# A change to a kernel

A Trainium2 kernel in raw Bass. Each change is traced through the code before it is run; then its result is given, and at the end why.

## The inputs

The reference program's inputs, by name, type and shape:

~~~text
x: float32 [16, 256, 2048]
ctx_4096: float32 [16, 256, 2048]
L0_ffn_W: float32 [2048, 2048]
L0_ffn_b: float32 [2048]
L0_ffn_A: float32 [64, 2048]
L0_ffn_B: float32 [2048, 64]
L0_ffn_gate_w: float32 [4, 2048]
L0_ffn_gate_b: float32 [4]
L1_xattn_conv_w: float32 [1, 2, 7]
L1_xattn_bn_gamma: float32 [1]
L1_xattn_bn_beta: float32 [1]
L1_ffn_router_weight: float32 [64, 2048]
L1_ffn_router_bias: float32 [64]
L1_ffn_expert_bias: float32 [64, 2048]
~~~

## The kernel

This version passes the check below. Parts that the changes do not touch are left out, as marked.

~~~python
import math
import numpy as np
import concourse.bass as bass
from concourse import mybir
from concourse.alu_op_type import AluOpType as ALU
from contextlib import ExitStack
FP32 = mybir.dt.float32
FP16 = mybir.dt.float16
BF16 = mybir.dt.bfloat16
UINT8 = mybir.dt.uint8
ACT = mybir.ActivationFunctionType
AX = mybir.AxisListType
P = 128
# ... lines 14 to 46 left out
def counted(eng, n):
    return n if isinstance(n, int) else eng.snap(eng.to_reg(n))
def attention_phase(nc, x, ctx, xT, dft, x1, x1_sums, wT, w_split, w_sums):
    NB, L, D = x.shape
    TT = L // P
    CW = 512
    CH = D // CW
    CT = CW // P
# ... lines 55 to 58 left out
    NEG = -3.0e38
# ... lines 60 to 62 left out
    AFTER_LN, AFTER_S, AFTER_F, AFTER_C, AFTER_T, AFTER_I, AFTER_Q = 1, 2, 3, 4, 5, 6, 7
    stack = ExitStack()
    sb = lambda name, shape, dt=FP32: stack.enter_context(nc.sbuf_tensor(name, shape, dt))
    pb = lambda name, shape: stack.enter_context(nc.psum_tensor(name, shape, FP32))
    sems = []
    def sem(name):
        sems.append(nc.alloc_semaphore(name))
        return sems[-1]
    with stack:
# ... lines 72 to 89 left out
        top = [sb(f"top{i}", [P, CT, 16]) for i in range(2)]
# ... lines 91 to 101 left out
        mv = sb("mv", [P, TT, 2])
        std = sb("std", [P, TT])
# ... lines 104 to 197 left out
        def _(pool):
# ... lines 199 to 202 left out
            def step(it, k):
# ... lines 204 to 220 left out
                bb = (k - AFTER_I) // CH
                pool.dma_start(x1[bass.ds(it + bb // 2, 1), :, c * CT:(c + 1) * CT, bb % 2 * L:(bb % 2 + 1) * L].rearrange("a p j t -> p (a j) t"), xo[s][:]).then_inc(x1_out[s], 16)
            def sums_step(it, k):
# ... lines 224 to 227 left out
                s, c, bb = kk % 2, kk % CH, kk // CH
# ... lines 229 to 358 left out
        def _(act):
# ... lines 360 to 363 left out
            def step(it, k):
# ... lines 365 to 413 left out
                if h is not None:
# ... lines 415 to 418 left out
                    bb = 2 * it + kk // CH
# ... lines 420 to 547 left out
def ffn_phase(nc, x1, x1_sums, w_split, w_sums, loraT, bias, gateT, gate_b, ctxT, ident_d, xn3, rows3, masks, feat, keep, bad):
    NPAIR, _, KT, T = x1.shape
    L = T // 2
    D = KT * P
    OT = KT
# ... lines 553 to 556 left out
    QT = T // P
    LAG, RING = 2, 4
    WR = 2
    CR = 8
    NCH, CK = 4, KT // 4
    GT, GU = 4, 8
    NGRP = KT // GT
    MOVES = (1.0, 0.8, 0.6, 0.5, 0.4)
    COUNTS = len(MOVES) + 1
    WINDOW = 16
# ... lines 567 to 571 left out
    TOKENS_PER_STD = L * math.exp(-z * z / 2) / math.sqrt(2 * math.pi)
    AIM = 2.0 * (keep - WINDOW // 2) - L
    NEG = -3.0e38
    CHUNK_UNITS = 2 * CK
    UNITS = 2 * KT
    stack = ExitStack()
    sb = lambda name, shape, dt=FP32: stack.enter_context(nc.sbuf_tensor(name, shape, dt))
    sems = []
    def sem(name):
        sems.append(nc.alloc_semaphore(name))
        return sems[-1]
    with stack:
        xr = [sb(f"xr{i}", [P, KT, T]) for i in range(2)]
        xh, xl = sb("xh", [P, KT, T], FP16), sb("xl", [P, KT, T], FP16)
        sq = sb("sq", [P, CK, T])
        g32 = sq[:].rearrange("p k t -> p (k t)")[:, 0:KT * (R + NG)].rearrange("p (k r) -> p k r", k=KT)
# ... lines 588 to 603 stand in the diff
        gb = sb("gb", [P, NG])
        bcol = sb("bcol", [P, OT])
        ident = sb("ident2", [P, P])
        ones = sb("ones", [P, P])
        minus1 = sb("minus1", [P, 1], FP16)
# ... lines 609 to 627 stand in the diff
        w_in = [sem(f"w_in{i}") for i in range(WR)]
# ... lines 629 to 644 stand in the diff
        STATS2 = 8
        SUMS3 = {7: 0, 9: 1, 13: 2}
        def pairs(eng, pair, tail):
# ... lines 648 to 657 left out
        least = lambda i, n: not isinstance(i, int) or i >= n
        first = lambda i: not least(i, 1)
        is_last = lambda i: isinstance(i, int) and i == NPAIR - 1
        ended = lambda i: isinstance(i, int) and i == NPAIR
        def square_at(i, c):
            return NCH * i + c
        @block.sync
        def _(sp):
# ... lines 666 to 676 left out
            def pair(i, s, u):
                for o in range(OT):
# ... lines 679 to 681 left out
                    if o >= WR or not first(i):
                        sp.wait_ge(main_mm, OT * i + (o - WR + 1))
# ... lines 684 to 686 left out
        def _(pool):
            pool.memset(ones[:], 1.0).then_inc(k_set, 1)
            pool.memset(minus1[:], -1.0).then_inc(k_set, 1)
            pool.memset(eps[:, 0:1], EPS).then_inc(k_set, 1)
            pool.memset(eps[:, 1:2], EPS * W_SCALE ** 2).then_inc(k_set, 1)
# ... lines 692 to 697 stand in the diff
                load_ctx(0, n)
# ... lines 699 to 741 stand in the diff
                if not first(i) and o + 1 in NORM3:
                    centre3(i, s, NORM3[o + 1])
            def step(i, s, o):
# ... lines 745 to 760 stand in the diff
            def tail(i, s, u):
                for o in range(max(NORM3) + 1):
                    step(i, s, o)
# ... lines 764 to 766 left out
        def _(pe):
            pe.wait_ge(k_in, 80)
            pe.wait_ge(k_set, 4)
            pe.wait_ge(ws_in, 16)
            for c in range(OT // OG):
                pe.matmul(acc[c][0:R + 1, :], ones[:, 0:R + 1], xr[1][:, c, :], start=True, stop=True).then_inc(wsum_mm, 1)
            pe.wait_ge(g_lo, 1)
            for part_, g in enumerate((gh, gl)):
                for k in range(KT):
                    mm = pe.matmul(ps_g[0:1, 0:R + NG], minus1[:], g[:, k, :], start=part_ == 0 and k == 0, stop=part_ == 1 and k == KT - 1)
            mm.then_inc(gsum_mm, 1)
            def main(i, o):
# ... lines 779 to 785 stand in the diff
                        if k % CK == 0:
                            pe.wait_ge(hi_ok, NCH * i + k // CK + 1)
                        product(k, 0, xh, k == 0)
                        product(k, 1, xh, False)
                    for k in range(KT):
                        c = k // CK
                        if k % CK == 0 and c == POOL_LOW:
                            pe.wait_ge(low2_ok, i + 1)
                        elif k % CK == 0:
                            pe.wait_ge(lo_ok, (NCH - 1) * i + c + (c < POOL_LOW))
# ... lines 796 to 806 left out
            def stats(red, done):
                pe.matmul(ps_s[:], ones[:], red[:, 0, :], start=True, stop=True)
                pe.matmul(ps_q[:], ones[:], red[:, 1, :], start=True, stop=True).then_inc(done, 1)
            def stats2(i):
                if not first(i):
                    pe.wait_ge(arhs_ok, i)
                if least(i, 2):
                    pe.wait_ge(var3_ok, i - 1)
                    pe.wait_ge(mean3_ok, i - 1)
                pe.wait_ge(r_in, 16 * (i + 1))
# ... lines 817 to 823 stand in the diff
                pe.wait_ge(gsum_ok, 1)
                if not first(i):
                    pe.wait_ge(low_ok, 4 * i)
                for q in range(QT):
                    t = slice(q * P, (q + 1) * P)
# ... lines 829 to 831 left out
                    mm = pe.matmul(raw[:, q, :], mean2[0:1, t], gsum[:], start=False, stop=True)
# ... lines 833 to 837 left out
            def pair(i, s, u):
                for o in range(OT):
# ... lines 840 to 846 left out
                    if o == LAG:
# ... lines 848 to 851 left out
                        for q in range(QT):
                            mm = pe.transpose(ps_s[0:R, q * P:(q + 1) * P], low[:, q, :], ident[:])
                        mm.then_inc(low_t, 1)
                    if o == LAG + 1 and not first(i):
                        stats3(i)
                for o in range(OT - LAG - 1, OT):
                    correct(i, s, o)
            stats2(0)
            pe.wait_ge(aug_ok, OT // OG)
            pairs(pe, pair, lambda i, s, u: stats3(i))
# ... lines 862 to 868 stand in the diff
                    act.wait_ge(g_lo, 1)
                else:
                    act.wait_ge(part_ok, at)
                act.activation(sq[:], src[:, c * CK:(c + 1) * CK, :], ACT.Square).then_inc(sq_ok, 1)
            def high(i, s, n_in):
                if not first(i):
                    act.wait_ge(main_mm, OT * i)
# ... lines 876 to 888 left out
            def deviation3(i):
                act.wait_ge(var3_ok, i)
                if least(i, 2):
                    act.wait_ge(row_out, 32 * (i - 1))
                act.activation(s3[:], r3[:], ACT.Sqrt, bias=eps[:, 0:1]).then_inc(std3, 1)
            def sums(i, s, o):
                for n in range(4 * o, 4 * o + 4):
                    at = UNITS * (i - 1) + n
                    act.wait_ge(cmax_ok, at + 1)
# ... lines 898 to 918 stand in the diff
                act.dma_start(xn3[bass.ds(i - 1, 1), :, k, :].rearrange("a p k t -> p (a k) t"), xr[s][:, k, :]).then_inc(x_out[s][c], 16)
            def stores(i, s):
                act.wait_ge(mask_ok, 2 * KT * i)
                act.wait_ge(std3, i)
                act.dma_start(masks[bass.ds(i - 1, 1), :, :, :].rearrange("a p k t -> p (a k) t"), mk[s][:]).then_inc(m_out[s], 16)
                act.dma_start(rows3[0:1, bass.ds(i - 1, 1), :].rearrange("r a t -> r (a t)"), mean3[0:1, :]).then_inc(row_out, 16)
                act.dma_start(rows3[1:2, bass.ds(i - 1, 1), :].rearrange("r a t -> r (a t)"), s3[0:1, :]).then_inc(row_out, 16)
            def load_x1(i, s, u, c):
                if first(i):
# ... lines 928 to 942 left out
            def step(i, s, u, o):
                q, r = o // GT, o % GT
                if not first(i):
                    trail(i, 1 - s, o)
                if not is_last(i) and o - FEAT - 2 in range(0, 2 * NCH, 2):
                    load_x1(i, s, u, (o - FEAT - 2) // 2)
                if not is_last(i) and o == 12:
                    high(i + 1, 1 - s, 16 * (u + s + 1))
                if r:
                    count(i, q, 2 * r - 1)
# ... lines 953 to 960 stand in the diff
                    stores(i, 1 - s)
                if o in (4, 8, 12):
                    act.wait_ge(x2_ok, OT * i + o)
                    square(square_at(i, o // CK - 1), xr[s], o // CK - 1)
# ... lines 965 to 986 left out
            act.activation(gsum[:], ps_g[0:1, 0:R + NG], ACT.Copy).then_inc(gsum_ok, 1)
# ... lines 988 to 991 left out
        def _(dve):
            dve.wait_ge(k_in, 80)
            for c in range(OT // OG):
                dve.wait_ge(wsum_mm, c + 1)
# ... lines 996 to 1017 stand in the diff
                dve.wait_ge(mean_ok, i + 1)
                dve.tensor_tensor(msq[:], mean[:], mean[:], ALU.mult).then_inc(m_sq, 1)
                dve.wait_ge(m_sq, n + 1)
                dve.scalar_tensor_tensor(var[:], ps_q[:], 1.0 / D, msq[:], ALU.mult, ALU.subtract).then_inc(var_ok, 1)
            def low_parts(i, s):
                for c in range(NCH):
                    if c == POOL_LOW:
                        continue
                    k = slice(c * CK, (c + 1) * CK)
                    dve.wait_ge(hi_ok, NCH * i + c + 1)
                    dve.tensor_tensor(xl[:, k, :], xr[s][:, k, :], xh[:, k, :], ALU.subtract).then_inc(lo_ok, 1)
            def norm2(i, s):
                if not first(i):
                    dve.wait_ge(g_mm, i)
                    dve.wait_ge(arow_ok, i)
                variance(mean2, r2[s], st2_mm, mean2_ok, msq_ok, var2_ok, i, 0 if first(i) else 2 * i - 1)
            def scale2(i, s):
                dve.wait_ge(std2, i + 1)
                dve.reciprocal(r2[s][:], msq[:]).then_inc(r2_ok, 1)
            def means_row(i):
                if not first(i):
                    dve.wait_ge(out_mm, OT * i)
                dve.wait_ge(mean2_ok, i + 1)
                dve.tensor_copy(arhs[R:R + 1, :], mean2[R:R + 1, :]).then_inc(arow_ok, 1)
            def gates(i):
# ... lines 1043 to 1048 left out
                dve.tensor_tensor(sc[:], sc[:], gb[:].unsqueeze(1).broadcast_to([P, QT, NG]), ALU.add).then_inc(sc_ok, 1)
                dve.wait_ge(sc_ok, n + 2)
                dve.tensor_reduce(mx[:], sc[:], AX.X, ALU.max).then_inc(sc_ok, 1)
                dve.wait_ge(sc_ok, n + 3)
                dve.tensor_tensor(nb[:], sc[:], mx[:].unsqueeze(2).broadcast_to([P, QT, NG]), ALU.is_lt).then_inc(sc_ok, 1)
                dve.wait_ge(sc_ok, n + 4)
                for r in (1, 2):
                    dve.tensor_tensor(nb[:, :, r], nb[:, :, r], nb[:, :, r - 1], ALU.mult).then_inc(sc_ok, 1)
# ... lines 1057 to 1062 stand in the diff
                    dve.tensor_tensor(low[:, :, RANKS[r]:RANKS[r + 1]], raw[:, :, RANKS[r]:RANKS[r + 1]], nb[:, :, r:r + 1].broadcast_to([P, QT, w]), ALU.mult).then_inc(low_ok, 1)
            def moments(i, q):
                g = NGRP * i + q
                ctx = lambda c: ct[(GT * q + c // 2) % CR][:, (c % 2) * L:(c % 2 + 1) * L]
                n_bn = counted(dve, GU * (g + 1))
                for c in range(GU):
                    n = GT * q + c // 2
                    dve.wait_ge(c_in[n % CR], 16 * (KT // CR) * i + 16 * (n // CR + 1))
                    dve.bn_stats(st6[:, c, :], ctx(c)).then_inc(bn_ok, 1)
                dve.wait_ge(k_in, 80)
                dve.wait_ge(bn_ok, n_bn)
# ... lines 1074 to 1130 stand in the diff
                dve.wait_ge(bad_ok, 3 * i - 2)
                dve.tensor_reduce(wrong[:], kept[:], AX.X, ALU.max).then_inc(bad_ok, 1)
                dve.wait_ge(bad_ok, 3 * i - 1)
                dve.tensor_tensor(bad[:], bad[:], wrong[:], ALU.max).then_inc(bad_ok, 1)
                dve.wait_ge(bad_ok, 3 * i)
            def norm3(i):
                if least(i, 2):
                    dve.wait_ge(row_out, 32 * (i - 1))
                    dve.wait_ge(xn3_ok, NCH * (i - 1))
                variance(mean3, r3, st3_mm, mean3_ok, msq_ok, var3_ok, i - 1, 2 * i - (1 if ended(i) else 0))
                dve.wait_ge(std3, i)
                dve.reciprocal(r3[:], s3[:]).then_inc(r3_ok, 1)
            def features(i, s, n):
# ... lines 1144 to 1148 left out
                dve.wait_ge(k_in, 80)
                if n == 0 and least(i, 2):
                    dve.wait_ge(feat_ok, n_pairs)
                dve.wait_ge(x2_ok, n_x2)
                dve.wait_ge(xn3_ok, n_tile)
                dve.wait_ge(mask_ok, n_next)
                if n >= 4 or least(i, 2):
                    dve.wait_ge(csum_ok, n_used)
# ... lines 1157 to 1174 stand in the diff
                    for n in range(4 * (o - FEAT), 4 * (o - FEAT) + 4, 2):
                        features(i, s, n)
            def take(i, s, o):
                at = OT * i + o
# ... lines 1179 to 1189 stand in the diff
                    trail(i, 1 - s, u, o)
                if r == 0:
                    moments(i, q)
# ... lines 1193 to 1200 left out
                if 12 <= o < OT - 1:
                    take(i, s, o + 1)
                if not is_last(i) and o == 14:
# ... lines 1204 to 1224 stand in the diff
                for o in range(OT):
                    step(i, s, u, o)
            def tail(i, s, u):
# ... lines 1228 to 1234 stand in the diff
            scale2(0, 0)
            means_row(0)
            gates(0)
# ... lines 1238 to 1240 left out
def exact_masks_phase(nc, ctxT, xn3, masks, feat, bad, keep):
    NPAIR, _, KT, T = ctxT.shape
    L = T // 2
    NEG = -3.0e38
# ... lines 1245 to 1249 left out
    sb = lambda name, shape, dt=FP32: stack.enter_context(nc.sbuf_tensor(name, shape, dt))
    sems = []
    def sem(name):
        sems.append(nc.alloc_semaphore(name))
        return sems[-1]
    with stack:
# ... lines 1256 to 1260 left out
        top = sb("top_e", [P, 8])
        kept, other = sb("kept_e", [P, 2, L]), sb("other_e", [P, 2, L])
        four = sb("four_e", [P, 4, 2])
        any_bad = stack.enter_context(nc.psum_tensor("any_bad", [1, 1], FP32))
        ones_set, flag_mm, flag_ok, c_in, x_in, take_ok, mask_ok, stored, feat_ok, tile_ok = map(sem, (
# ... lines 1266 to 1291 left out
        def _(dve):
# ... lines 1293 to 1296 left out
            with dve.If(again > 0):
                with dve.Fori(0, NPAIR) as i, dve.Fori(0, KT) as n:
# ... lines 1299 to 1303 left out
                    for b in range(2):
                        t = slice(b * L, (b + 1) * L)
                        src = c[:, t]
                        for r in range(ROUNDS):
# ... lines 1308 to 1323 left out
                            src = left[:, t]
# ... lines 1325 to 1344 left out
def channel_gates_phase(nc, feat, conv_w, gamma, beta, shift_d, ident_d, att, keep, L):
    _, _, NB, J = feat.shape
    G = J // 2
    W = 2 * P
# ... lines 1349 to 1353 left out
    sb = lambda name, shape, dt=FP32: stack.enter_context(nc.sbuf_tensor(name, shape, dt))
    sem = lambda name: stack.enter_context(nc.semaphore(name))
    with stack:
# ... lines 1357 to 1420 left out
        def _(dve):
# ... lines 1422 to 1433 left out
            for tap in range(2 * TAPS):
                ch, k = tap // TAPS, tap % TAPS
                for c in range(2):
                    src, w = y[:, 2 * c + ch, k:k + W], cw[:, tap:tap + 1]
# ... lines 1438 to 1465 left out
def experts_phase(nc, xn3, rows3, masks, att, routerT, router_b, expert_b, tail_rows, ident_d, out):
    NPAIR, _, KT, T = xn3.shape
    L = T // 2
    D = KT * P
    QT = T // P
    E = routerT.shape[1]
    A = E + 2
    NCH = 4
    CK = KT // NCH
    TOP = 8
    RING = 4
    STEPS = 14 + 2 * QT
    stack = ExitStack()
    sb = lambda name, shape, dt=FP32: stack.enter_context(nc.sbuf_tensor(name, shape, dt))
    pb = lambda name, shape: stack.enter_context(nc.psum_tensor(name, shape, FP32))
    sem = lambda name: stack.enter_context(nc.semaphore(name))
    with stack:
        xr = [sb(f"x3_{i}", [P, KT, T]) for i in range(2)]
        mk = [sb(f"mk3_{i}", [P, KT, T], UINT8) for i in range(2)]
        m3 = [sb(f"m3_{i}", [P, T]) for i in range(2)]
        s3 = [sb(f"s3_{i}", [P, T]) for i in range(2)]
        gc = [sb(f"gc{i}", [P, CK, T]) for i in range(NCH)]
        sq = [sb(f"sq3_{i}", [P, CK, T]) for i in range(2)]
# ... lines 1489 to 1493 left out
        pick = sb("pick", [A, P])
# ... lines 1495 to 1498 left out
        mean, msq, r4 = sb("mean4", [P, QT]), sb("msq4", [P, QT]), sb("r4", [P, QT])
        mx, ws, rw = sb("mx4", [P, QT]), sb("ws4", [P, QT]), sb("rw4", [P, QT])
        lt, sc, lm = sb("lt", [P, QT, E]), sb("sc4", [P, QT, E]), sb("lm", [P, QT, E])
        top = sb("top4", [P, QT, TOP])
# ... lines 1503 to 1526 left out
        least = lambda i, n: not isinstance(i, int) or i >= n
# ... lines 1528 to 1807 left out
    NB, L, D = t["x"].shape
# ... lines 1809 to 1831 left out
    NB, L, D = x.shape
# ... lines 1833 to 1837 left out
    for row in range(P):
# ... lines 1839 to 1859 left out
    NB, L, D = arrays["x"].shape
# ... lines 1861 to 1865 left out
~~~

## The check

Each version is built for the chip and then run in the instruction-level simulator with its race detector on. The run must end, and the outputs must be finite and agree with the reference within bounds. A version can fail by a data race, a semaphore race, a deadlock, NaN or inf, wrong values, a read of memory that it has not written, or a refusal by the build. The simulator fills memory that was never written with NaN and refuses most reads of bytes that still belong to an earlier tile. The race detector takes semaphore waits and drains, with what follows from them, as order. Queue order serves between TensorE's matmuls and transposes, except in the row-tile case below; on another engine it does not order a compute instruction's write after an earlier compute instruction's read, whatever the distance. It also counts as data races, when nothing orders them, two engines on one PSUM bank and 32-partition quadrant, reads included; two matmuls from different row tiles of one tiling mode into one bank and quadrant; and two Pool instructions in which different Q7 cores both read or both write the same 16 partitions, the cores being counted from each operand's start partition. A wait on an engine's compute instruction covers its earlier compute instructions. Most reads of SBUF or PSUM bytes last written under another tensor's name are refused, padding included.

## Change 1, to the kernel above

~~~diff
--- before.py
+++ after.py
@@ -588,16 +588,16 @@
         ws = [sb(f"ws{i}", [P, KT, 2, P], FP16) for i in range(WR)]
         mk = [sb(f"mk{i}", [P, KT, T], UINT8) for i in range(2)]
         ct = [sb(f"ct{i}", [P, T]) for i in range(CR)]
-        cut = [sb(f"cut{i}", [P, 2, L]) for i in range(2)]
-        top = sb("top2", [P, 2, WINDOW])
-        rank, pick, vk = sb("rank", [P, WINDOW]), sb("pick_k", [P, 2, WINDOW]), sb("vk", [P, 2])
+        cut = sb("cut", [P, 2, L])
+        top = sb("top2", [P, GU, WINDOW])
+        rank, pick, vk = sb("rank", [P, WINDOW]), sb("pick_k", [P, GU, WINDOW]), sb("vk", [P, GU])
         st6, mv = sb("st6", [P, GU, 6]), sb("mv2", [P, GU, 2])
-        std, guess = sb("std_c", [P, GU]), [sb(f"minus_guess{i}", [P, GU]) for i in range(2)]
+        guess = [sb(f"minus_guess{i}", [P, GU]) for i in range(2)]
         slope, off = [sb(f"slope{i}", [P, GU]) for i in range(2)], sb("off", [P, GU])
         above = [sb(f"above{i}", [P, GU]) for i in range(2)]
-        limit, kth = [sb(f"limit{i}", [P, GU]) for i in range(2)], [sb(f"kth{i}", [P, GU]) for i in range(2)]
+        kth, half = [sb(f"kth{i}", [P, GU]) for i in range(2)], sb("keep_half", [P, 1])
         kept, wrong = sb("kept", [P, UNITS]), sb("wrong", [P, 1])
-        signs = [sb(f"signs{i}", [P, L], BF16) for i in range(2)]
+        signs, unused = sb("signs", [P, GT, T], BF16), [sb(f"unused{i}", [P, L], BF16) for i in range(2)]
         aug = sb("aug", [R + 1, OT * P])
         gh, gl = sb("gh", [P, KT, R + NG], FP16), sb("gl", [P, KT, R + NG], FP16)
         gsum = sb("gsum", [1, R + NG])
@@ -609,19 +609,16 @@
         eps = sb("eps2", [P, 2])
         red2, red3 = sb("red2", [P, 2, T]), sb("red3", [P, 2, T])
         mean2, r2, msq = sb("mean2", [P, T]), [sb(f"r2_{i}", [P, T]) for i in range(2)], sb("msq", [P, T])
-        part = msq
         mean3, s3, r3 = sb("mean3", [P, T]), sb("s3", [P, T]), sb("r3", [P, T])
-        ev = sb("ev", [P, T])
-        sf = [ev[:, b * L:(b + 1) * L] for b in range(2)]
         low = sb("low", [P, QT, R])
+        sf = [low[:].rearrange("p q r -> p (q r)"), sb("sf", [P, L])[:]]
         rc, mx = sb("rc", [P, QT]), sb("mx", [P, QT])
         sc, nb = sb("sc", [P, QT, NG]), sb("nb", [P, QT, NG])
         arhs = sb("arhs", [R + 1, T])
-        cf = [sb(f"cf{i}", [P, L]) for i in range(4)]
         fp = sb("feat_pair", [P, 4, 2, KT])
         acc = [stack.enter_context(nc.psum_tensor(f"acc{i}", [P, T], FP32)) for i in range(RING)]
         ps_s, ps_q, ps_g, ps_a = (stack.enter_context(nc.psum_tensor(n, [P, 512], FP32)) for n in ("ps_s", "ps_q", "ps_g", "ps_a"))
-        unread = ps_a[:].rearrange("p (h l) -> p h l", h=2)
+        cf = [ps_a[:, 0:L], ps_a[:, L:2 * L]] + [sb(f"cf{i}", [P, L])[:] for i in range(2)]
         raw = ps_g[:, 0:QT * (R + NG)].rearrange("p (q r) -> p q r", q=QT)
         rcol = ps_g[:, QT * (R + NG):QT * (R + NG) + QT]
         x_in = [[sem(f"x1_in{i}_{c}") for c in range(NCH)] for i in range(2)]
@@ -629,16 +626,17 @@
         c_in = [sem(f"c_in{i}") for i in range(CR)]
         x_out = [[sem(f"xn3_out{i}_{c}") for c in range(NCH)] for i in range(2)]
         m_out = [sem(f"mask_out{i}") for i in range(2)]
-        (k_in, ws_in, wsum_mm, aug_ok, r_in, k_set, g_hi, g_lo, gsum_mm, gsum_ok, hi_ok, lo_ok, low2_ok, sq_ok, part_ok, sum_ok, st2_mm, mean2_ok, msq_ok, var2_ok,
+        (k_in, ws_in, wsum_mm, aug_ok, r_in, k_set, g_hi, g_lo, gsum_mm, gsum_ok, hi_ok, lo_ok, low2_ok, sq_ok, part_ok, sum_ok, sqsum_ok, fold_ok, st2_mm, mean2_ok, msq_ok, var2_ok,
          std2, r2_ok, g_mm, rcol_mm, rc_ok, sc_ok, low_ok, low_t, arhs_ok, arow_ok, main_mm, out_mm, ev_ok, x2_ok,
          st3_mm, mean3_ok, var3_ok, std3, r3_ok, cent_ok, xn3_ok, cmax_ok, smax_ok, csum_ok, xsum_ok,
-         feat_ok, red_ok, row_out, bn_ok, mv_ok, std_ok, init_ok, guess_ok, off_ok, sign_ok, fin_ok, ind_ok, cut_ok, top_ok, kth_ok, mask_ok, bad_ok) = map(sem, (
-             "k2_in", "w_sums_in", "w_sums_mm", "aug_ok", "red2_in", "k2_set", "g_hi", "g_lo", "gsum_mm", "gsum_ok", "x_hi", "x_lo", "x_lo2", "sq_ok", "part_ok", "sum_ok", "st2_mm", "mean2_ok", "msq_ok", "var2_ok",
+         feat_ok, red3_ok, row_out, bn_ok, mv_ok, std_ok, guess_ok, off_ok, sign_ok, fin_ok, cut_ok, top_ok, kth_ok, mask_ok, bad_ok) = map(sem, (
+             "k2_in", "w_sums_in", "w_sums_mm", "aug_ok", "red2_in", "k2_set", "g_hi", "g_lo", "gsum_mm", "gsum_ok", "x_hi", "x_lo", "x_lo2", "sq_ok", "part_ok", "sum_ok", "sqsum_ok", "sq_fold", "st2_mm", "mean2_ok", "msq_ok", "var2_ok",
              "std2", "r2_ok", "g_mm", "rcol_mm", "rc_ok", "sc_ok", "low_ok", "low_t", "arhs_ok", "arow_ok", "main_mm", "out_mm", "ev_ok", "x2_ok",
              "st3_mm", "mean3_ok", "var3_ok", "std3", "r3_ok", "cent_ok", "xn3_ok", "cmax_ok", "smax_ok", "csum_ok", "xsum_ok",
-             "feat_ok", "red_ok", "row_out", "bn_ok", "mv_ok", "std_ok", "init_ok", "guess_ok", "off_ok", "sign_ok", "fin_ok", "ind_ok", "cut_ok", "top_ok", "kth_ok", "mask_ok", "bad_ok"))
+             "feat_ok", "red3_ok", "row_out", "bn_ok", "mv_ok", "std_ok", "guess_ok", "off_ok", "sign_ok", "fin_ok", "cut_ok", "top_ok", "kth_ok", "mask_ok", "bad_ok"))
         block = stack.enter_context(nc.Block())
         SC_STEPS = 6
+        SUM_ADDS = KT - 2
         NORM3 = {2 + 2 * c: c for c in range(NCH)}
         FEAT = 4
         POOL_LOW = 2
@@ -692,6 +690,7 @@
             pool.memset(bad[:], 0.0).then_inc(k_set, 1)
             for w in range(WINDOW):
                 pool.memset(rank[:, w:w + 1], w + 1.0).then_inc(k_set, 1)
+            pool.memset(half[:], keep - 0.5 * L).then_inc(k_set, 1)
             def load_ctx(i, n):
                 pool.dma_start(ct[n % CR][:], ctxT[bass.ds(i, 1), :, n, :].rearrange("a p t -> p (a t)")).then_inc(c_in[n % CR], 16)
             for n in range(CR):
@@ -699,43 +698,31 @@
             def centre3(i, s, c):
                 n_stats = counted(pool, i)
                 v = xr[s][:, c * CK:(c + 1) * CK, :]
-                pool.wait_ge(k_set, 5 + WINDOW)
+                pool.wait_ge(k_set, 6 + WINDOW)
                 pool.wait_ge(mean3_ok, n_stats)
                 pool.tensor_tensor(v, v, mean3[:].unsqueeze(1).broadcast_to([P, CK, T]), ALU.subtract).then_inc(cent_ok, 1)
             def scale3(i, s, c):
                 n_stats, n_cent = counted(pool, i), counted(pool, NCH * (i - 1) + c + 1)
                 v = xr[s][:, c * CK:(c + 1) * CK, :]
-                pool.wait_ge(k_set, 5 + WINDOW)
+                pool.wait_ge(k_set, 6 + WINDOW)
                 pool.wait_ge(r3_ok, n_stats)
                 pool.wait_ge(cent_ok, n_cent)
                 pool.tensor_tensor(v, v, r3[:].unsqueeze(1).broadcast_to([P, CK, T]), ALU.mult).then_inc(xn3_ok, 1)
             def low_part(i, s):
                 k = slice(POOL_LOW * CK, (POOL_LOW + 1) * CK)
                 n_hi = counted(pool, NCH * i + POOL_LOW + 1)
-                pool.wait_ge(k_set, 5 + WINDOW)
+                pool.wait_ge(k_set, 6 + WINDOW)
                 pool.wait_ge(hi_ok, n_hi)
                 pool.tensor_tensor(xl[:, k, :], xr[s][:, k, :], xh[:, k, :], ALU.subtract).then_inc(low2_ok, 1)
-            def cut_tile(i, o):
-                g, n = (o // GT - 1) % 2, (o - GT) % KT
-                at = KT * i + o - GT
-                n_fin, n_top, n_ind = counted(pool, 2 * (NGRP * i + o // GT)), counted(pool, 6 * (at - 1)), counted(pool, 2 * at + 2)
-                pool.wait_ge(k_set, 5 + WINDOW)
-                pool.wait_ge(fin_ok, n_fin)
-                if o >= GT + 2 or not first(i):
-                    pool.wait_ge(top_ok, n_top)
-                for bb in range(2):
-                    u = 2 * (n % GT) + bb
-                    pool.tensor_scalar(cut[n % 2][:, bb, :], ct[n % CR][:, bb * L:(bb + 1) * L], limit[g][:, u:u + 1], NEG, ALU.is_gt, ALU.mult).then_inc(ind_ok, 1)
-                pool.wait_ge(k_set, 5 + WINDOW)
-                pool.wait_ge(ind_ok, n_ind)
-                c = cut[n % 2][:].rearrange("p b t -> p (b t)")
-                pool.tensor_tensor(c, c, ct[n % CR][:], ALU.add).then_inc(cut_ok, 1)
             def load_next(i, o):
                 if not (o + GT >= KT and is_last(i)) and not ended(i):
-                    n_mask = counted(pool, 2 * (KT * i + o - GT + 1))
-                    pool.wait_ge(k_set, 5 + WINDOW)
-                    pool.wait_ge(mask_ok, n_mask)
-                    load_ctx(i + (o + GT) // KT, (o + GT) % KT)
+                    first_tile = o - o % GT
+                    for j in range(2):
+                        n = first_tile + 2 * (o % GT - 2) + j
+                        n_mask = counted(pool, 2 * (KT * i + n - GT + 1))
+                        pool.wait_ge(k_set, 6 + WINDOW)
+                        pool.wait_ge(mask_ok, n_mask)
+                        load_ctx(i + (n + GT) // KT, (n + GT) % KT)
             def norm3(i, s, o):
                 if not first(i) and o in NORM3:
                     scale3(i, s, NORM3[o])
@@ -745,16 +732,9 @@
                 masked = (o >= GT or not first(i)) and not (ended(i) and o >= GT)
                 if o == 12 and not is_last(i):
                     low_part(i + 1, 1 - s)
-                if masked and o % GT == 0:
-                    cut_tile(i, o)
-                if o % GT < GT - 1:
-                    if masked:
-                        cut_tile(i, o + 1)
-                    norm3(i, 1 - s, o)
-                if masked:
+                norm3(i, 1 - s, o)
+                if masked and o % GT >= 2:
                     load_next(i, o)
-                if o % GT == GT - 1:
-                    norm3(i, 1 - s, o)
             def pair(i, s, u):
                 for o in range(OT):
                     step(i, s, o)
@@ -779,7 +759,7 @@
                 b = o % RING
                 pe.wait_ge(w_in[o % WR], 16 * (OT // WR) * i + 16 * (o // WR + 1))
                 if o >= RING or not first(i):
-                    pe.wait_ge(ev_ok, OT * i + o - RING + 1)
+                    pe.wait_ge(x2_ok, OT * i + o - RING + 1)
                 product = lambda k, a, x, start: pe.matmul(acc[b][:], ws[o % WR][:, k, a, :], x[:, k, :], start=start, stop=False)
                 if o == 0:
                     for k in range(KT):
@@ -817,7 +797,8 @@
                 stats(red2, st2_mm)
             def stats3(i):
                 pe.wait_ge(arhs_ok, NPAIR if ended(i) else i + 1)
-                pe.wait_ge(sum_ok, 2 * square_at(i, 0))
+                pe.wait_ge(red3_ok, i)
+                pe.wait_ge(part_ok, NCH * i)
                 stats(red3, st3_mm)
             def gates(i, s):
                 pe.wait_ge(mean2_ok, i + 1)
@@ -862,7 +843,7 @@
         @block.scalar
         def _(act):
             act.wait_ge(k_in, 80)
-            act.wait_ge(k_set, 4)
+            act.wait_ge(k_set, 6 + WINDOW)
             act.activation(gh[:], g32, ACT.Copy, scale=W_SCALE).then_inc(g_hi, 1)
             def square(at, src, c):
                 if isinstance(at, int) and at == 0:
@@ -898,21 +879,28 @@
                     if n or least(i, 2):
                         act.wait_ge(csum_ok, at)
                         act.wait_ge(xsum_ok, at)
-                    act.activation(unread[:, 0, :], cf[n % 4][:], ACT.Copy, accum_out=fp[:, 1, n % 2, n // 2:n // 2 + 1]).then_inc(csum_ok, 1)
-                    act.activation(unread[:, 1, :], xr[s][:, n // 2, (n % 2) * L:(n % 2 + 1) * L], ACT.Copy, accum_out=fp[:, 3, n % 2, n // 2:n // 2 + 1]).then_inc(xsum_ok, 1)
+                    act.activation(unused[0][:], cf[n % 4], ACT.Copy, accum_out=fp[:, 1, n % 2, n // 2:n // 2 + 1]).then_inc(csum_ok, 1)
+                    act.activation(unused[1][:], xr[s][:, n // 2, (n % 2) * L:(n % 2 + 1) * L], ACT.Copy, accum_out=fp[:, 3, n % 2, n // 2:n // 2 + 1]).then_inc(xsum_ok, 1)
                 if o == KT // 2 - 1:
                     act.wait_ge(xsum_ok, UNITS * i)
                     act.wait_ge(smax_ok, UNITS * i)
                     act.activation(feat[:, :, bass.ds(2 * (i - 1), 2), :], fp[:], ACT.Copy).then_inc(feat_ok, 1)
             def count(i, q, n):
                 g = NGRP * i + q
+                if n == COUNTS - 1 and (not isinstance(g, int) or g >= 1):
+                    act.wait_ge(cut_ok, GT * g)
                 act.wait_ge(guess_ok, COUNTS * g + n + 1)
                 for u in range(GU):
                     at = GU * COUNTS * g + GU * n + u
-                    if not isinstance(at, int) or at >= 2:
+                    if n < COUNTS - 1 and (not isinstance(at, int) or at >= 2):
                         act.wait_ge(sign_ok, at - 1)
-                    k = GT * q + u // 2
-                    act.activation(signs[u % 2][:], ct[k % CR][:, (u % 2) * L:(u % 2 + 1) * L], ACT.Sign, bias=guess[q % 2][:, u:u + 1], accum_out=above[q % 2][:, u:u + 1]).then_inc(sign_ok, 1)
+                    k, t = GT * q + u // 2, slice((u % 2) * L, (u % 2 + 1) * L)
+                    act.activation(signs[:, u // 2, t] if n == COUNTS - 1 else unused[u % 2][:], ct[k % CR][:, t], ACT.Sign, bias=guess[q % 2][:, u:u + 1], accum_out=above[q % 2][:, u:u + 1]).then_inc(sign_ok, 1)
+                if n == COUNTS - 1:
+                    act.wait_ge(sign_ok, GU * COUNTS * (g + 1))
+                    if not isinstance(g, int) or g >= 2:
+                        act.wait_ge(kth_ok, 3 * (g - 1))
+                    act.activation(kth[q % 2][:], above[q % 2][:], ACT.Identity, bias=half[:], scale=-0.5).then_inc(fin_ok, 1)
             def store_x(i, s, c):
                 k = slice(c * CK, (c + 1) * CK)
                 act.wait_ge(xn3_ok, NCH * (i - 1) + c + 1)
@@ -953,8 +941,11 @@
                 if not first(i) and FEAT <= o < FEAT + KT // 2:
                     sums(i, 1 - s, o - FEAT)
                 if r == 0:
-                    act.wait_ge(mv_ok, GU * (NGRP * i + q + 1))
-                    act.activation(std[:], mv[:, :, 1], ACT.Sqrt).then_inc(std_ok, 1)
+                    g = NGRP * i + q
+                    if not isinstance(g, int) or g >= 2:
+                        act.wait_ge(off_ok, len(MOVES) * (g - 1))
+                    act.wait_ge(mv_ok, GU * (g + 1))
+                    act.activation(slope[q % 2][:], mv[:, :, 1], ACT.Sqrt, scale=(0.5 / TOKENS_PER_STD) ** 2).then_inc(std_ok, 1)
                 if r < 3:
                     count(i, q, 2 * r)
                 if o == 6 and not first(i):
@@ -996,22 +987,34 @@
                 dve.tensor_scalar(aug[R:R + 1, c * T:(c + 1) * T], acc[c][R:R + 1, :], -1.0, None, ALU.mult).then_inc(aug_ok, 1)
             dve.wait_ge(g_hi, 1)
             dve.scalar_tensor_tensor(gl[:], g32, W_SCALE, gh[:], ALU.mult, ALU.subtract).then_inc(g_lo, 1)
-            def chunk_sums(at, src, c, red):
-                if not isinstance(at, int) or at >= 1:
-                    dve.wait_ge(sum_ok, 2 * at)
-                dve.tensor_reduce(part[:], src[:, c * CK:(c + 1) * CK, :].rearrange("p k t -> p t k"), AX.X, ALU.add).then_inc(red_ok, 1)
-                for which in range(2):
-                    if which:
-                        dve.wait_ge(sq_ok, at + 1)
-                        dve.wait_ge(sum_ok, 2 * at + 1)
-                        dve.tensor_reduce(part[:], sq[:].rearrange("p k t -> p t k"), AX.X, ALU.add).then_inc(part_ok, 1)
-                        dve.wait_ge(part_ok, at + 1)
-                    else:
-                        dve.wait_ge(red_ok, at + 1)
-                    if c:
-                        dve.tensor_tensor(red[:, which, :], red[:, which, :], part[:], ALU.add).then_inc(sum_ok, 1)
-                    else:
-                        dve.tensor_copy(red[:, which, :], part[:]).then_inc(sum_ok, 1)
+            def chunk_sums(i, src, c):
+                at, k = NCH * i + c, c * CK
+                if c == 0:
+                    if least(i, 1):
+                        dve.wait_ge(st3_mm, i)
+                        dve.wait_ge(red3_ok, i)
+                    dve.tensor_tensor(red3[:, 0, :], src[:, 0, :], src[:, 1, :], ALU.add).then_inc(sum_ok, 1)
+                else:
+                    dve.wait_ge(sum_ok, SUM_ADDS * i + CK * c - 1)
+                    dve.tensor_tensor(red3[:, 0, :], red3[:, 0, :], src[:, k, :], ALU.add).then_inc(sum_ok, 1)
+                dve.wait_ge(sq_ok, at + 1)
+                dve.tensor_tensor(sq[:, 0:2, :], sq[:, 0:2, :], sq[:, 2:4, :], ALU.add).then_inc(fold_ok, 1)
+                if c:
+                    dve.wait_ge(sum_ok, SUM_ADDS * i + CK * c)
+                    dve.tensor_tensor(red3[:, 0, :], red3[:, 0, :], src[:, k + 1, :], ALU.add).then_inc(sum_ok, 1)
+                dve.wait_ge(fold_ok, at + 1)
+                if c == 0:
+                    dve.tensor_tensor(red3[:, 1, :], sq[:, 0, :], sq[:, 1, :], ALU.add).then_inc(part_ok, 1)
+                else:
+                    dve.wait_ge(part_ok, at)
+                    dve.tensor_tensor(red3[:, 1, :], red3[:, 1, :], sq[:, 0, :], ALU.add).then_inc(sqsum_ok, 1)
+                dve.wait_ge(sum_ok, SUM_ADDS * i + CK * c + 1)
+                dve.tensor_tensor(red3[:, 0, :], red3[:, 0, :], src[:, k + 2, :], ALU.add).then_inc(sum_ok, 1)
+                if c:
+                    dve.wait_ge(sqsum_ok, (NCH - 1) * i + c)
+                    dve.tensor_tensor(red3[:, 1, :], red3[:, 1, :], sq[:, 1, :], ALU.add).then_inc(part_ok, 1)
+                dve.wait_ge(sum_ok, SUM_ADDS * i + CK * c + 2)
+                dve.tensor_tensor(red3[:, 0, :], red3[:, 0, :], src[:, k + 3, :], ALU.add).then_inc(sum_ok if c < NCH - 1 else red3_ok, 1)
             def variance(mean, var, st, mean_ok, m_sq, var_ok, i, n):
                 dve.wait_ge(st, i + 1)
                 dve.tensor_scalar(mean[:], ps_s[:], 1.0 / D, None, ALU.mult).then_inc(mean_ok, 1)
@@ -1057,6 +1060,7 @@
                     dve.wait_ge(sc_ok, n + 4 + r)
                 if not first(i):
                     dve.wait_ge(low_t, i)
+                    dve.wait_ge(smax_ok, UNITS * (i - 1))
                 dve.tensor_copy(low[:, :, 0:RANKS[0]], raw[:, :, 0:RANKS[0]]).then_inc(low_ok, 1)
                 for r in range(3):
                     w = RANKS[r + 1] - RANKS[r]
@@ -1074,57 +1078,67 @@
                 for c in range(GU):
                     dve.bn_aggr(mv[:, c, :], st6[:, c, :]).then_inc(mv_ok, 1)
             def first_guess(i, q):
-                g = NGRP * i + q
-                dve.wait_ge(std_ok, g + 1)
-                dve.tensor_scalar(slope[q % 2][:], std[:], 0.5 / TOKENS_PER_STD, None, ALU.mult).then_inc(init_ok, 1)
-                dve.scalar_tensor_tensor(guess[q % 2][:], std[:], -z, mv[:, :, 0], ALU.mult, ALU.subtract).then_inc(guess_ok, 1)
+                dve.wait_ge(std_ok, NGRP * i + q + 1)
+                dve.scalar_tensor_tensor(guess[q % 2][:], slope[q % 2][:], -2.0 * z * TOKENS_PER_STD, mv[:, :, 0], ALU.mult, ALU.subtract).then_inc(guess_ok, 1)
             def move_guess(i, q, n):
                 g = NGRP * i + q
                 dve.wait_ge(sign_ok, GU * COUNTS * g + GU * (n + 1))
-                if n == 0:
-                    dve.wait_ge(init_ok, g + 1)
                 dve.scalar_tensor_tensor(off[:], above[q % 2][:], AIM, slope[q % 2][:], ALU.subtract, ALU.mult).then_inc(off_ok, 1)
                 dve.wait_ge(off_ok, len(MOVES) * g + n + 1)
                 dve.wait_ge(guess_ok, COUNTS * g + n + 1)
                 dve.scalar_tensor_tensor(guess[q % 2][:], off[:], -MOVES[n], guess[q % 2][:], ALU.mult, ALU.add).then_inc(guess_ok, 1)
-            def end_guess(i, q):
-                g = NGRP * i + q
-                dve.wait_ge(sign_ok, GU * COUNTS * (g + 1))
-                if not isinstance(g, int) or g >= 2:
-                    dve.wait_ge(cut_ok, GT * (g - 1))
-                dve.tensor_scalar(limit[q % 2][:], guess[q % 2][:], -1.0, None, ALU.mult).then_inc(fin_ok, 1)
-                dve.tensor_scalar(kth[q % 2][:], above[q % 2][:], -0.5, keep - 0.5 * L, ALU.mult, ALU.add).then_inc(fin_ok, 1)
-            def mask_tile(i, s, u, o):
-                at = KT * i + o - GT
-                n, g = (o - GT) % KT, (o // GT - 1) % 2
-                m = mk[s if o >= GT else 1 - s]
+            def select(i, o, j):
+                at = KT * i + o - o % GT - GT + j
+                n, g = (o - o % GT - GT + j) % KT, NGRP * i + o // GT - 1
                 n_cut, n_top = counted(dve, at + 1), counted(dve, 6 * at + 2)
-                n_rep, n_all = counted(dve, 6 * at + 4), counted(dve, 6 * at + 6)
+                n_rep = counted(dve, 6 * at + 4)
+                c = cut
+                if j == 0:
+                    dve.wait_ge(fin_ok, g + 1)
+                    if not isinstance(g, int) or g >= 1:
+                        dve.wait_ge(kth_ok, 3 * g)
+                if j or not isinstance(g, int) or g >= 1:
+                    dve.wait_ge(top_ok, 6 * at)
+                dve.scalar_tensor_tensor(c[:].rearrange("p b t -> p (b t)"), signs[:, j, :], NEG, ct[n % CR][:], ALU.mult, ALU.min).then_inc(cut_ok, 1)
                 dve.wait_ge(k_in, 80)
                 dve.wait_ge(cut_ok, n_cut)
                 for b in range(2):
-                    dve.max(top[:, b, 0:8], cut[n % 2][:, b, :]).then_inc(top_ok, 1)
+                    dve.max(top[:, 2 * j + b, 0:8], c[:, b, :]).then_inc(top_ok, 1)
                 dve.wait_ge(k_in, 80)
                 dve.wait_ge(top_ok, n_top)
                 for b in range(2):
-                    dve.match_replace(cut[n % 2][:, b, :], top[:, b, 0:8], cut[n % 2][:, b, :], NEG).then_inc(top_ok, 1)
-                k2 = kth[g][:, 2 * (n % GT):2 * (n % GT) + 2].unsqueeze(2).broadcast_to([P, 2, WINDOW])
-                dve.wait_ge(fin_ok, 2 * (NGRP * i + o // GT))
-                dve.tensor_tensor(pick[:], rank[:].unsqueeze(1).broadcast_to([P, 2, WINDOW]), k2, ALU.is_equal).then_inc(kth_ok, 1)
+                    dve.match_replace(c[:, b, :], top[:, 2 * j + b, 0:8], c[:, b, :], NEG).then_inc(top_ok, 1)
                 dve.wait_ge(k_in, 80)
                 dve.wait_ge(top_ok, n_rep)
                 for b in range(2):
-                    dve.max(top[:, b, 8:16], cut[n % 2][:, b, :]).then_inc(top_ok, 1)
-                dve.wait_ge(top_ok, n_all)
-                dve.wait_ge(kth_ok, 3 * at + 1)
+                    dve.max(top[:, 2 * j + b, 8:16], c[:, b, :]).then_inc(top_ok, 1)
+            def picks(i, o):
+                g = NGRP * i + o // GT - 1
+                k2 = kth[(o // GT - 1) % 2][:].unsqueeze(2).broadcast_to([P, GU, WINDOW])
+                dve.tensor_tensor(pick[:], rank[:].unsqueeze(1).broadcast_to([P, GU, WINDOW]), k2, ALU.is_equal).then_inc(kth_ok, 1)
+                dve.wait_ge(top_ok, 6 * GT * (g + 1))
+                dve.wait_ge(kth_ok, 3 * g + 1)
                 dve.tensor_tensor(pick[:], pick[:], top[:], ALU.mult).then_inc(kth_ok, 1)
-                dve.wait_ge(kth_ok, 3 * at + 2)
+                dve.wait_ge(kth_ok, 3 * g + 2)
                 dve.tensor_reduce(vk[:], pick[:], AX.X, ALU.add).then_inc(kth_ok, 1)
-                dve.wait_ge(kth_ok, 3 * at + 3)
-                if o == GT and least(i, 2):
+            def mark(i, s, u, o):
+                g = NGRP * i + o // GT - 1
+                m = mk[s if o >= GT else 1 - s]
+                dve.wait_ge(kth_ok, 3 * (g + 1))
+                if o == GT + 2 and least(i, 2):
                     dve.wait_ge(m_out[s], 16 * u)
-                for b in range(2):
-                    dve.tensor_scalar(m[:, n, b * L:(b + 1) * L], ct[n % CR][:, b * L:(b + 1) * L], vk[:, b:b + 1], 0.0, ALU.is_ge, ALU.add, accum_out=kept[:, 2 * n + b:2 * n + b + 1]).then_inc(mask_ok, 1)
+                for v in range(GU):
+                    n = (o - o % GT - GT + v // 2) % KT
+                    b = v % 2
+                    dve.tensor_scalar(m[:, n, b * L:(b + 1) * L], ct[n % CR][:, b * L:(b + 1) * L], vk[:, v:v + 1], 0.0, ALU.is_ge, ALU.add, accum_out=kept[:, 2 * n + b:2 * n + b + 1]).then_inc(mask_ok, 1)
+            def mask_step(i, s, u, o):
+                if o % GT < 2:
+                    select(i, o, 2 * (o % GT))
+                    select(i, o, 2 * (o % GT) + 1)
+                if o % GT == 1:
+                    picks(i, o)
+                if o % GT == 2:
+                    mark(i, s, u, o)
             def check_masks(i):
                 dve.wait_ge(mask_ok, UNITS * i)
                 dve.tensor_scalar(kept[:], kept[:], float(keep), None, ALU.not_equal).then_inc(bad_ok, 1)
@@ -1157,18 +1171,18 @@
                     dve.wait_ge(smax_ok, n_used)
                 for b in range(2):
                     t = slice(b * L, (b + 1) * L)
-                    dve.tensor_tensor_reduce(out=cf[(n + b) % 4][:], in0=mk[s][:, k, t], in1=xr[s][:, k, t], scale=1.0, scalar=NEG, op0=ALU.mult, op1=ALU.max,
+                    dve.tensor_tensor_reduce(out=cf[(n + b) % 4], in0=mk[s][:, k, t], in1=xr[s][:, k, t], scale=1.0, scalar=NEG, op0=ALU.mult, op1=ALU.max,
                                              accum_out=fp[:, 0, b, k:k + 1]).then_inc(cmax_ok, 1)
                 for b in range(2):
                     dve.wait_ge(k_in, 80)
                     dve.wait_ge(cmax_ok, (n_now, n_next)[b])
                     t = slice(b * L, (b + 1) * L)
-                    dve.tensor_tensor_reduce(out=sf[b], in0=xr[s][:, k, t], in1=cf[(n + b) % 4][:], scale=1.0, scalar=NEG, op0=ALU.subtract, op1=ALU.max,
+                    dve.tensor_tensor_reduce(out=sf[b], in0=xr[s][:, k, t], in1=cf[(n + b) % 4], scale=1.0, scalar=NEG, op0=ALU.subtract, op1=ALU.max,
                                              accum_out=fp[:, 2, b, k:k + 1]).then_inc(smax_ok, 1)
             def trail(i, s, u, o):
                 if o == 0:
                     dve.wait_ge(x2_ok, OT * i)
-                    chunk_sums(square_at(i, 0) - 1, xr[s], NCH - 1, red3)
+                    chunk_sums(i - 1, xr[s], NCH - 1)
                 if o == 1:
                     norm3(i)
                 if FEAT <= o < FEAT + KT // 2:
@@ -1179,11 +1193,9 @@
                 dve.wait_ge(out_mm, at + 1)
                 if o >= 1 or not first(i):
                     dve.wait_ge(x2_ok, at)
-                if not first(i) and FEAT <= o < FEAT + KT // 2:
-                    dve.wait_ge(smax_ok, UNITS * (i - 1) + 4 * (o - FEAT + 1))
-                dve.tensor_tensor(ev[:], acc[o % RING][:], r2[s][:], ALU.mult).then_inc(ev_ok, 1)
+                dve.tensor_tensor(acc[o % RING][:], acc[o % RING][:], r2[s][:], ALU.mult).then_inc(ev_ok, 1)
                 dve.wait_ge(ev_ok, at + 1)
-                dve.scalar_tensor_tensor(xr[s][:, o, :], ev[:], bcol[:, o:o + 1], xr[s][:, o, :], ALU.add, ALU.add).then_inc(x2_ok, 1)
+                dve.scalar_tensor_tensor(xr[s][:, o, :], acc[o % RING][:], bcol[:, o:o + 1], xr[s][:, o, :], ALU.add, ALU.add).then_inc(x2_ok, 1)
             def step(i, s, u, o):
                 q, r = o // GT, o % GT
                 if not first(i):
@@ -1204,21 +1216,17 @@
                     means_row(i + 1)
                     gates(i + 1)
                 if o >= GT or not first(i):
-                    mask_tile(i, s, u, o)
+                    mask_step(i, s, u, o)
                 if o == GT - 1 and not first(i):
                     check_masks(i)
                 if o in SUMS3:
                     c = SUMS3[o]
-                    if c == 0 and not first(i):
-                        dve.wait_ge(st3_mm, i)
                     dve.wait_ge(x2_ok, OT * i + CK * (c + 1))
-                    chunk_sums(square_at(i, c), xr[s], c, red3)
+                    chunk_sums(i, xr[s], c)
                 if o == STATS2 + 2 and not is_last(i):
                     norm2(i + 1, 1 - s)
                 if r < 3:
                     move_guess(i, q, 2 * r)
-                else:
-                    end_guess(i, q)
                 if o == STATS2 + 3 and not is_last(i):
                     scale2(i + 1, 1 - s)
             def pair(i, s, u):
@@ -1228,7 +1236,7 @@
                 for o in range(FEAT + KT // 2):
                     trail(i, 1 - s, u, o)
                     if o < GT:
-                        mask_tile(i, s, u, o)
+                        mask_step(i, s, u, o)
                 check_masks(i)
             low_parts(0, 0)
             norm2(0, 0)
~~~

### Trace

1. The diff, hunk by hunk.
 - Buffers: `cut` becomes one tile. `top`, `pick`, `vk` grow to `GU` units. `std`, `limit`, `ev`, `part` go. `half` and `unused` are new, and `signs` becomes [P, GT, T].
 - `sf[0]` becomes a view of `low`. `cf[0]` and `cf[1]` become the two halves of PSUM tensor `ps_a`.
 - Semaphores: `sqsum_ok`, `fold_ok`, `red3_ok` are added; `red_ok`, `init_ok`, `ind_ok` go; `SUM_ADDS = KT - 2`.
 - Pool: `half` memset, `k_set` 6 + WINDOW, `cut_tile` removed, `load_next` loads two tiles in steps r = 2 and 3.
 - PE: the ring wait moves to `x2_ok`; `stats3` waits on `red3_ok` and `part_ok`.
 - ACT: `sums` writes `unused`; `count` writes `unused` or `signs` and ends with `kth`; Sqrt writes `slope`.
 - DVE: new `chunk_sums`, `first_guess`, `select`, `picks`, `mark`; `take` works in place in `acc`.

2. Space, with T = 512 and L = 256. `cut`, `ev` and `cf` give back 2048 bytes each. `signs` with `unused` adds 4096, `sf` adds 1024, `top` and `pick` add 768 together. The rest is tens of bytes. The net is slightly negative, so no overflow arises here.

3. Does `k_set` add up? ones, minus1, two eps and bad make 5, WINDOW ranks follow, then `half`: 6 + WINDOW. ACT waits for that total before it reads `half`. This agrees.

4. Do the `chunk_sums` counts work? With KT = 16, chunk 0 increments `sum_ok` three times (planes 0+1, 2, 3). Chunks 1 and 2 give four each, and chunk 3 gives three plus `red3_ok`. That is 14 = `SUM_ADDS`. Chunk 1 first waits for 3, then 4, 5, 6, each the exact previous add. `part_ok` is 4 per pair and `sqsum_ok` 3. The square branch waits `part_ok >= at`, then `sqsum_ok >= 3i + c`. For c = 0, `st3_mm >= i` protects `red3` against the PE read. The sums hold.

5. Selection: sign +1 times NEG, min with ct, gives NEG; sign -1 gives +3e38, min ct, hence ct. This is the same cut as before. Per tile, `cut_ok` rises by 1 and `top_ok` by 6. `select` waits for 6·at + 2 and 6·at + 4, and the next cut waits for 6·at. `picks` raises `kth_ok` three times per group, and `mark` waits 3(g+1). ACT rewrites `signs` only in count 5, after `cut_ok >= GT*g`: at g = 1 that is 4, all reads of group 0. These are ordered.

6. Pool loads: at o = 6, n = 4 and 5 wait for `mask_ok` 2 and 4; at o = 7, n = 6 and 7 wait for 6 and 8. `mark` at o = 6 makes 8. The slots match.

7. `take`: DVE writes `acc` in place with `r2` in SBUF, and PE re-enters that bank after `x2_ok >= OT*i + o - 3`, which is the later reader. Each DVE instruction has one PSUM tensor input. This is legal and ordered so far as printed.

8. Now `cf` in PSUM. `ps_a` is [P, 512] fp32, 2 KiB per partition: one bank. `cf[0] = ps_a[:, 0:L]` and `cf[1] = ps_a[:, L:2 * L]` share it in all four quadrants. DVE writes them in `features` and ACT reads them in `sums`. The question is whether every ACT access to the bank is ordered against every DVE access to it.
 - Take i = 1, o = 4. DVE in `features(…, 0)` issues `out=cf[0]`, `cmax_ok` 1, then `out=cf[1]`, `cmax_ok` 2. Between them there is no wait.
 - ACT for n = 0 has `at = 0` and waits `cmax_ok >= 1`. The `csum_ok` and `xsum_ok` waits are skipped. It then reads `cf[0]`.
 - So ACT reads the low half of the bank while DVE may still write the high half. Disjoint columns do not help: the Trainium skill's PSUM page says any two different engines on one bank and quadrant collide, reads included.

9. Could another wait close it? DVE's second loop waits on `k_in` and on `cmax_ok`, its own semaphore, then reads `cf[0]` from the same bank. Neither is an ACT completion. The `csum_ok` wait in `features` applies for `n >= 4 or least(i, 2)` and stands before the first loop, so it covers earlier units only. On ACT's side, `sums` at o = 4 (r = 0) precedes the std wait. The guesses ACT has waited for come from DVE steps before this `features` call. Nothing orders the ACT read of `cf[0]` against DVE's write of `cf[1]` or its reduce reading `cf[0]`. Before the change, the bank had only ACT's `unread` among these accesses, and `cf` lay in SBUF, where reads may overlap. Some ACT `trail` lines are left out, but they run before `sums`, and the exact wait `cmax_ok >= at + 1` is what starts the read. The pattern repeats at n = 4, 5.

10. Does `unused` have a second gap? At o = 5 (r = 1), ACT runs `count(…, 1)`, which ends with writes to `unused[0]` and `unused[1]`. Then `sums` with n = 4 writes `unused[0]` after waits on `cmax_ok` and `csum_ok`, which are not printed as covering those signs. The passing code guarded such repeated writes with `csum_ok` or `sign_ok`. Whether the detector needs that on ACT for two writes is less plain; it would be the same class of fault.

11. `sf[0]` over `low`: PE transposes `low` at o = 2, and DVE writes `sf[0]` from o = 4. The intervening `low_t` or `out_mm` waits lie partly in omitted lines, so this stays open. In the other direction, `gates` gained `smax_ok >= UNITS * (i - 1)`. For i + 1 that is UNITS·i, all units of the previous pair, so it closes.

12. Weighing: counts, values and space hold. The bank shared by DVE and ACT through `cf[0]` and `cf[1]` is unordered on every schedule from the first `features` call of pair 1. The `unused` writes come second and less surely. The forecast is a data race in the form of a PSUM bank conflict on `ps_a`.

Verdict before the run: it fails with a data race (chance of passing: 9 in 100).

### Result

The version failed with a data race.

~~~text
PsumBankConflict: PSUM bank conflict (core 0): Activation READ(ps_a) and the earlier DVE READ(ps_a) both use PSUM bank 7, partitions 0-31, and nothing orders them: the earlier instruction is DVE instruction #2718 and engine Activation is only synchronized with DVE instructions through #2713.
Prior Instruction I-18697 : DVE TENSOR_TENSOR_REDUCE_SUB_MAX wait:S[cmax_ok]>=2 out=[dt.float32@sf_set:[[256, 128], [1, 256]], dt.float32@feat_pair_set+80:[[128, 128], [1, 1]]] in=[dt.float32@xr0_set+256:[[8192, 128], [1, 256]], dt.float32@ps_a_set+256:[[512, 128], [1, 256]], -300000000000000000000000000000000000000, 1] isa_opcode=174 verify=True op_name=TENSOR_TENSOR_REDUCE_SUB_MAX rd1_en=True subdim=0 shape=CustomDveShape.TTSS imm2=0.0 row=2 perf_max=0 stateful=False 
Current Instruction I-13561 : ACT Activation wait:S[cmax_ok]>=1 out=[dt.bfloat16@unused0_set:[[256, 128], [1, 256]], dt.float32@feat_pair_set+32:[[128, 128], [1, 1]]] in=[dt.float32@ps_a_set:[[512, 128], [1, 256]], 0, 1, 0] func=ActivationFunctionType.Copy  update:S[csum_ok]++1
~~~

## Trying a fix

Step 8 found this: ACT's `cmax_ok` >= 1 read of `cf[0]` shares bank 7 with DVE's `cmax_ok` >= 2 SUB_MAX read at `ps_a_set+256`, `cf[1]`. ACT must follow both units' `smax_ok`. Step 10's `unused` overlap with `count` is mended by discarding into the consumed `cf`, which DVE reuses after `xsum_ok`.

~~~diff
--- before.py
+++ after.py
@@ -876,10 +876,11 @@
                 for n in range(4 * o, 4 * o + 4):
                     at = UNITS * (i - 1) + n
-                    act.wait_ge(cmax_ok, at + 1)
+                    act.wait_ge(smax_ok, at + (2 - n % 2))
                     if n or least(i, 2):
                         act.wait_ge(csum_ok, at)
                         act.wait_ge(xsum_ok, at)
-                    act.activation(unused[0][:], cf[n % 4], ACT.Copy, accum_out=fp[:, 1, n % 2, n // 2:n // 2 + 1]).then_inc(csum_ok, 1)
-                    act.activation(unused[1][:], xr[s][:, n // 2, (n % 2) * L:(n % 2 + 1) * L], ACT.Copy, accum_out=fp[:, 3, n % 2, n // 2:n // 2 + 1]).then_inc(xsum_ok, 1)
+                    act.activation(cf[n % 4], cf[n % 4], ACT.Copy, accum_out=fp[:, 1, n % 2, n // 2:n // 2 + 1]).then_inc(csum_ok, 1)
+                    act.wait_ge(csum_ok, at + 1)
+                    act.activation(cf[n % 4], xr[s][:, n // 2, (n % 2) * L:(n % 2 + 1) * L], ACT.Copy, accum_out=fp[:, 3, n % 2, n // 2:n // 2 + 1]).then_inc(xsum_ok, 1)
                 if o == KT // 2 - 1:
                     act.wait_ge(xsum_ok, UNITS * i)
@@ -1168,5 +1169,5 @@
                 dve.wait_ge(mask_ok, n_next)
                 if n >= 4 or least(i, 2):
-                    dve.wait_ge(csum_ok, n_used)
+                    dve.wait_ge(xsum_ok, n_used)
                     dve.wait_ge(smax_ok, n_used)
                 for b in range(2):
~~~

Each ACT access to `ps_a` now follows both DVE reductions of its pair of units, and DVE's next write follows the ACT discard. ACT needs only the current pair, while DVE needs earlier `xsum_ok` counts, so no cycle arises. `n_used` stands in a left-out line and likely counts through unit n - 3. No space is added. The remaining risk is that count or a further race that the first one hid. Chance of passing: 74 in 100.

The patched version passed the check.

The run confirms that the bank conflict is gone, in the simulator, since the patched version was not run on a chip. The patch cures the fault and keeps two `cf` tiles in PSUM. It gives up the overlap of ACT's sums with DVE's second reductions of the same pair of units, also for the two SBUF tiles. There a wait for the unit's own `smax_ok` is needed only because ACT now writes its discard into the tile, and `n` even waits one unit longer than that. `n_used` stayed a guess at a left-out line, and the discard into `cf` was not tested alone.

## Why change 1 failed

The deciding rule, in the message and on the Trainium skill's PSUM page, is that two engines on one bank and quadrant must be ordered, reads and disjoint columns included. Before the change `cf` lay in SBUF and only ACT's `unread` used `ps_a` among these accesses, so a wait for one unit was enough.

A chip would be harmed where the streams overlap: the same page measured a ScalarE read with a VectorE read as an error with mostly wrong data. This kernel was not run there.

The trace in hindsight. The forecast was right, by the right cause: steps 8 and 9 decided it and hold. The message names the read of `cf[1]`, a later access of the same unordered run than the write that step 8 spells out. Step 5 says "the same cut as before" but passes over sign 0: there the new cut gives the lesser of 0 and `ct`, where the old one kept `ct`. Recounted: `sum_ok` 3 + 4 + 4 + 3 = 14, the space net is -256 bytes from the tiles that step 2 sizes and about -324 with the small ones (`vk`, `half`, `std`, `limit`), and `mark` gives 8. Step 10 stays unproved: the result does not show it, and the patched version no longer has it, since `sums` discards into `cf`. Step 11 rested on left-out lines; the patched version keeps `sf[0]` over `low` and passes the simulator.

To carry over. When a buffer shared by two engines moves from SBUF into PSUM, check order per bank and quadrant between each access of one engine and each access of the other, reads against reads and other columns included. A wait that releases one half does not order the other engine's later work on the other half.
